# A change to a kernel

A Trainium2 kernel in raw Bass. Each change is traced through the code before it is run; then its result is given, and at the end why.

## The inputs

From the reference program:

~~~python
kernel_name = 'mk_recurrent_d1_jaxref_r2_c3c93b'
_drawn_inputs = setup_inputs
def setup_inputs(seed: int=0):
    np.random.seed(seed)
    _w = jnp.asarray
    def _L0_attn_setup():
        import jax, jax.numpy as jnp
        import numpy as np
        B, S, D, O = (8, 1024, 512, 512)
        key = jax.random.key(seed)
        k_in, k_a, k_bc = jax.random.split(key, 3)
        inputs = jax.random.normal(k_in, (B, S, D), dtype=jnp.float32)
        A = jax.random.uniform(k_a, (D,), minval=-0.99, maxval=0.99, dtype=jnp.float32)
        BC = jax.random.normal(k_bc, (D, O), dtype=jnp.float32) / D
        return {'inputs': inputs, 'A': A, 'BC': BC}
    _L0_attn_in = _L0_attn_setup()
    def _L0_ffn_setup():
        import jax, jax.numpy as jnp
        import numpy as np
        B, S, H, E = (2, 4096, 512, 8)
        SCALE = 0.5
        key = jax.random.key(seed)
        k1, k2 = jax.random.split(key)
        x = jax.random.normal(k1, (B, S, H), dtype=jnp.float32)
        gate_w = jax.random.normal(k2, (E, H), dtype=jnp.float32) * 0.02
        coeff = SCALE * (1.0 + 0.05 * jnp.arange(E, dtype=jnp.float32))
        expert_w = coeff[:, None, None] * jnp.eye(H, dtype=jnp.float32)
        return {'x': x, 'gate_w': gate_w, 'expert_w': expert_w}
    _L0_ffn_in = _L0_ffn_setup()
    _d = {'L0_attn_inputs': _L0_attn_in['inputs'], 'L0_attn_A': _L0_attn_in['A'], 'L0_attn_BC': _L0_attn_in['BC'], 'L0_ffn_gate_w': _L0_ffn_in['gate_w'], 'L0_ffn_expert_w': _L0_ffn_in['expert_w']}
    _x0 = _d['L0_attn_inputs']
    _d['L0_attn_inputs'] = jax.random.normal(jax.random.fold_in(jax.random.key(seed), 1), (4, 2048, 512), dtype=_x0.dtype)
    del _x0
    return _d
def setup_inputs(seed=0):
    import zlib
    import numpy as np
    out = dict(_drawn_inputs(seed))
    spreads = {}
    factors = {}
    for name, (base, spread) in spreads.items():
        noise = np.random.default_rng([zlib.crc32(name.encode()), seed]).standard_normal(out[name].shape)
        drawn = base * np.exp(spread * noise) if base else spread * noise
        out[name] = jnp.asarray(drawn.astype(out[name].dtype))
    for name, factor in factors.items():
        out[name] = (out[name] * factor).astype(out[name].dtype)
    return out
~~~

## The kernel

This version passes the check below. Parts that the changes do not touch are left out, as marked.

~~~python
from contextlib import ExitStack
import numpy as np
import concourse.bass as bass
from concourse import mybir
ALU = mybir.AluOpType
ACT = mybir.ActivationFunctionType
AX = mybir.AxisListType
F32 = mybir.dt.float32
F32R = mybir.dt.float32r
BF16 = mybir.dt.bfloat16
I32 = mybir.dt.int32
P = 128
EPS = 1e-5
def bass_recurrent_routed(nc, x_in, a_in, bc_in, gate_in, expert_in, out):
    BATCH, SEQ, D = x_in.shape
    E = gate_in.shape[0]
    O = bc_in.shape[1]
    TOKENS = BATCH * SEQ
    CH = D // P
    TPG = 2
    GT = TPG * P
    GROUPS = TOKENS // GT
    GPB = SEQ // GT
    BLOCKS = E * CH
    TILES = TOKENS // P + E - 1
    XR = 4
    WR = 2
    RR = 6
    OR = 3
    LOOPS = TILES // RR - 1
    PAD = 16
    ROW = D + O + PAD
    LINE = 8
    COLS = P // CH
    TROWS = E * TOKENS // P + 8
    FILL = 320
    PLANNED = -(-TILES // 16) * 16
    LATE = 1
    FIRST = 3
    SPLIT = 2
    TAIL = GROUPS - 3
    SIDE = 2
    Q = 32
    LAST = (GROUPS - 1) % 2
    EMPTY = TOKENS
    assert D == O and BLOCKS == GROUPS and CH == 4 and WR == 2 and GPB % 4 == 0 and GROUPS % 4 == 0
    rows = nc.dram_tensor("token_rows", (TOKENS, ROW), F32).ap()
    table = nc.dram_tensor("slot_table", (TROWS, P * LINE), I32).ap()
    table_flat = table.rearrange("r (q w) -> (r q) w", w=LINE)
    table_fill = table.rearrange("r q -> (r q)").rearrange("(p n f) -> p n f", p=P, f=FILL)
    x_flat = x_in.rearrange("b s d -> (b s) d")
    x_g = x_flat.rearrange("(g t p) d -> g p t d", p=P, t=TPG)
    rows_g = rows.rearrange("(g t p) d -> g p t d", p=P, t=TPG)
    out_flat = out.rearrange("b s d -> (b s) d")
    w_e = expert_in.rearrange("e (f i r) (j q) -> e f j r i q", i=CH, r=Q, q=P)
    with ExitStack() as ctx:
        def sb(name, shape, dt):
            return ctx.enter_context(nc.sbuf_tensor(name, shape, dt))
        def sem(name):
            return ctx.enter_context(nc.semaphore(name))
# ... lines 61 to 68 left out
        SIZES = {"x": XR * TPG * D, "hs": 2 * CH * GT, "s": 2 * TPG * (O + PAD), "w": WR * D}
        work = sb("work", [P, sum(SIZES.values())], F32)
        at = dict(zip(SIZES, np.cumsum([0, *SIZES.values()]).tolist()))
        def part(start, *shape):
            flat = work[:, start:start + int(np.prod(shape))]
            names = "abcd"[:len(shape)]
            if len(shape) == 1:
                return flat
            return flat.rearrange(f"p ({' '.join(names)}) -> p {' '.join(names)}", **dict(zip(names, shape)))
        x_sb = part(at["x"], XR, TPG, D)
        hs = part(at["hs"], 2, CH, GT)
        s_out = part(at["s"], 2, TPG, O + PAD)
        w_stage = part(at["w"], WR, D)
        hs_hi = [split[:, v, 0, :].rearrange("p (c n) -> p c n", c=CH) for v in range(2)]
        hs_lo = [split[:, v, 1, :].rearrange("p (c n) -> p c n", c=CH) for v in range(2)]
        gate_raw = work[0:E, at["hs"] + CH * GT:at["hs"] + CH * GT + D]
        bc_raw = part(at["s"], CH, O)
        empty_ids = w_lo[:, BLOCKS - 2:, :].rearrange("p b d -> p (b d)")[:, 0:FILL].bitcast(I32)
# ... lines 87 to 90 left out
        slot_tok = part(plan_at, TILES).bitcast(I32)
        assert plan_at >= at["w"] and plan_at + TILES <= sum(SIZES.values())
        blk_i = part(4 * ROW, P * LINE).bitcast(I32).rearrange("p (q w) -> p q w", w=LINE)
# ... lines 94 to 96 left out
        blk_f = plan[:, 0:P]
        past = plan[0:1, P:P + TILES * E].rearrange("p (j e) -> p j e", e=E)
        e_row_f = plan[0:1, P + TILES * E:sums_at]
        def sums(i, n=1):
            return plan[:, sums_at + i * E:sums_at + (i + n) * E]
# ... lines 102 to 113 left out
        HEAD = (RR - 1, RR - 3)
# ... lines 115 to 118 left out
        before = sb("before", [P, P], BF16)
# ... lines 120 to 140 left out
        placed = sb("placed", [P, TPG, E], F32)
# ... lines 142 to 149 left out
        def bank(name, n=1):
            return ctx.enter_context(nc.psum_tensor(name, [P, n, 512], F32))
        ps_xt = bank("ps_xt", 2)
        ps_s = bank("ps_s", 4)
        ps_gate = bank("ps_gate")
        ps_w = bank("ps_w")
        xt_ps = ps_xt[:, :, :].rearrange("p a b -> p (a b)").rearrange("p (c n) -> p c n", c=CH)
        USED = (CH - 1) * COLS + E
# ... lines 158 to 164 left out
        slot_ps = ps_gate[:, 0, TPG * P:TPG * P + P]
# ... lines 166 to 184 left out
        blk_loaded = sem("blk_loaded")
# ... lines 186 to 208 left out
        hi_done = sem("hi_done")
        lo_done = sem("lo_done")
# ... lines 211 to 217 left out
        gate_step = sem("gate_step")
        onehot_ready = sem("onehot_ready")
        seen_ready = sem("seen_ready")
        rank_done = sem("rank_done")
# ... lines 222 to 231 left out
        blk_f_ready = sem("blk_f_ready")
        slot_turned = sem("slot_turned")
        slot_tok_ready = sem("slot_tok_ready")
# ... lines 235 to 243 left out
        def rounds(U, it, c, ring):
            return (U // ring) * it + c // ring
        def wait(engine, semaphore, count):
            if not (isinstance(count, int) and count <= 0):
                engine.wait_ge(semaphore, count)
        def block_of(whole, e, c):
            f = c % CH
            return whole[:, bass.ds(CH * (e + c // CH), CH), f * P:(f + 1) * P]
        @block.sync
        def _(sp):
            def load_x(it, c):
                nc.sync.dma_start(x_sb[:, c % XR], x_g[4 * it + c]).then_inc(x_loaded[c % XR], 16)
            def next_x(it, c):
                sp.wait_ge(xt_done, 4 * it + c + 1)
                load_x(it, c + XR)
            def copy_x(it, c):
                nc.sync.dma_start(rows_g[4 * it + c][:, :, 0:D], x_g[4 * it + c]).then_inc(x_copied, 16)
            def store_x(it, c):
                sp.wait_ge(x_loaded[c % XR], 16 * (rounds(4, it, c, XR) + 1))
                nc.sync.dma_start(rows_g[4 * it + c][:, :, 0:D], x_sb[:, c % XR]).then_inc(x_stored[c % XR], 16)
            def store_s(it, c):
                sp.wait_ge(s_taken, TPG * (4 * it + c + 1))
                sp.wait_ge(mv_taken, 4 * it + c + 1)
                nc.sync.dma_start(rows_g[4 * it + c][:, :, D:D + O + PAD], s_out[:, c % 2]).then_inc(s_stored[c % 2], 16)
            def load_w(it, c):
                wait(sp, wt_done, 4 * it + c - WR + 1)
                for j in range(CH):
                    nc.sync.dma_start(w_stage[Q * j:Q * (j + 1), c % WR].rearrange("r (i q) -> r i q", i=CH),
                                      w_e[it + c // CH, c % CH, j]).then_inc(w_loaded[c % WR], 16)
# ... lines 273 to 294 left out
            for c in range(GROUPS - 4, GROUPS):
# ... lines 296 to 299 left out
                if c < GROUPS - 1:
                    store_s(0, c)
            sp.wait_ge(mv_taken, GROUPS)
            for t in range(TPG):
                sp.wait_ge(s_taken, TPG * (GROUPS - 1) + t + 1)
                nc.sync.dma_start(rows_g[GROUPS - 1][:, t, D:D + O + PAD], s_out[:, LAST, t]).then_inc(s_stored[LAST], 16)
        @block.gpsimd
        def _(pool):
# ... lines 308 to 315 left out
            nc.gpsimd.iota(prio[:, :, :], [[0, TPG], [-1, E]], base=E, channel_multiplier=0,
                           allow_small_or_imprecise_dtypes=True).then_inc(const_ready, 1)
            nc.gpsimd.iota(e_base[:, :, :], [[0, TPG], [TOKENS // P, E]], base=0, channel_multiplier=0,
                           allow_small_or_imprecise_dtypes=True).then_inc(const_ready, 1)
            nc.gpsimd.iota(j_col[:, :], [[0, 1]], base=0, channel_multiplier=1,
                           allow_small_or_imprecise_dtypes=True).then_inc(const_ready, 1)
            nc.gpsimd.iota(token_id[:, :, :, :], [[GT, 2], [P, TPG], [0, LINE]], base=-2 * GT,
                           channel_multiplier=1).then_inc(const_ready, 1)
            nc.gpsimd.memset(gate_col[:, :, :], 0.0).then_inc(const_ready, 1)
            nc.gpsimd.iota(j_first[:, :], [[1, FIRST]], base=0, channel_multiplier=0,
                           allow_small_or_imprecise_dtypes=True).then_inc(const_ready, 1)
            nc.gpsimd.iota(slot_first[:, :], [[P, FIRST]], base=0, channel_multiplier=1,
                           allow_small_or_imprecise_dtypes=True).then_inc(const_ready, 1)
            nc.gpsimd.iota(j_row[:, :], [[1, TILES]], base=0, channel_multiplier=0,
                           allow_small_or_imprecise_dtypes=True).then_inc(const_ready, 1)
            pool.wait_ge(const_ready, 15)
            nc.gpsimd.affine_select(out=ident[:, :], in_=ident[:, :], compare_op=ALU.not_equal, fill=1.0,
# ... lines 333 to 335 left out
            pool.wait_ge(const_ready, 17)
            def add_identity(it, c):
                f = Q * (c % CH)
                w = w_stage[:, c % WR, 0:Q]
                diagonal = bass.AP(w.tensor, w.offset, [w.ap[0], (P + Q, CH), (1, Q)])
                pool.wait_ge(w_loaded[c % WR], 16 * CH * (rounds(4, it, c, WR) + 1))
                nc.gpsimd.tensor_tensor(diagonal, diagonal, ident[:, f:f + Q].unsqueeze(1).to_broadcast([P, CH, Q]),
                                        ALU.add).then_inc(w_ready, 1)
            def count(it, c):
                pool.wait_ge(onehot_ready, 4 * it + c + 1)
                wait(pool, rank_done, 4 * it + c)
                wait(pool, seen_ready, 4 * it + c)
                nc.gpsimd.tensor_tensor(seen[:, (c + 1) % 2], seen[:, c % 2], onehot[:, c % 2],
                                        ALU.add).then_inc(seen_ready, 1)
            def low_part(it, c):
                pool.wait_ge(hi_done, 4 * it + c + 1)
                wait(pool, s_done, TPG * (4 * it + c - 1))
                nc.gpsimd.tensor_tensor(hs_lo[c % 2], hs[:, c % 2], hs_hi[c % 2],
                                        ALU.subtract).then_inc(lo_done, 1)
            def next_ids(it, c):
                v = c % 2
                wait(pool, id_stored[v], 32 * rounds(4, it, c, 2))
                pool.wait_ge(shift_ready, 4 * it + c + 1)
                nc.gpsimd.tensor_copy(token_id[:, v, :, 1:3].bitcast(F32), mv[:, c % 4])
                nc.gpsimd.tensor_tensor(token_id[:, v, :, 0:1], token_id[:, v, :, 0:1],
                                        id_step[:, 0:1].unsqueeze(1).to_broadcast([P, TPG, 1]),
                                        ALU.add).then_inc(id_ready, 1)
            def scatter_ids(it, c):
                u = c % 4
                pool.wait_ge(table_empty, 16)
                pool.wait_ge(id_ready, 4 * it + c + 1)
                pool.wait_ge(slot_ready, 4 * it + c + 1)
                for t in range(TPG):
                    nc.gpsimd.indirect_dma_start(
                        out=table_flat, out_offset=bass.IndirectOffsetOnAxis(ap=slot_id[:, u, t:t + 1], axis=0),
                        in_=token_id[:, c % 2, t], in_offset=None,
                        bounds_check=E * TOKENS - 1, oob_is_err=False).then_inc(id_stored[c % 2], 16)
            pool.wait_ge(bc_loaded, 16)
            nc.gpsimd.tensor_copy(bc_hi[:, SIDE:], bc_raw[:, SIDE:]).then_inc(bc_last_hi, 1)
            low_part(0, 0)
            pool.wait_ge(bc_lo_done, 2)
            nc.gpsimd.memset(s_out[:, :, :, O + 2:], 0.0).then_inc(pad_ready, 1)
            next_ids(0, 0)
            add_identity(0, 0)
            def group(it, c):
                count(it, c)
                low_part(it, c + 1)
                next_ids(it, c + 1)
                scatter_ids(it, c)
                add_identity(it, c + 1)
            for c in range(TAIL):
                group(0, c)
            count(0, TAIL)
            scatter_ids(0, TAIL)
            low_part(0, TAIL + 1)
            count(0, TAIL + 1)
            next_ids(0, TAIL + 1)
            scatter_ids(0, TAIL + 1)
            next_ids(0, TAIL + 2)
            scatter_ids(0, TAIL + 2)
            add_identity(0, TAIL + 1)
            add_identity(0, TAIL + 2)
            for v in range(2):
                pool.wait_ge(id_stored[v], 32 * (GROUPS // 2))
            def first_ids(j):
                pool.wait_ge(slot2_ready, 1)
                nc.gpsimd.indirect_dma_start(
                    out=ids2[:, j], out_offset=None, in_=table_flat,
                    in_offset=bass.IndirectOffsetOnAxis(ap=slot2[:, j:j + 1], axis=0),
                    bounds_check=TROWS * P - 1, oob_is_err=False).then_inc(ids2_loaded[j], 16)
            def all_ids():
                pool.wait_ge(blk_row_ready, 1)
                pool.wait_ge(lo_done, GROUPS)
                nc.gpsimd.indirect_dma_start(
                    out=blk_i[0:PLANNED].rearrange("p q w -> p (q w)"), out_offset=None, in_=table,
                    in_offset=bass.IndirectOffsetOnAxis(ap=blk_row[0:PLANNED, 0:1], axis=0),
                    bounds_check=TROWS - 1, oob_is_err=False).then_inc(blk_loaded, 16)
            def gather(it, c):
                u = c % RR
                n = RR * it + c
                pool.wait_ge(x_copied, 16 * (XR - 1))
                for v in range(XR):
                    pool.wait_ge(x_stored[v], 16 * (GROUPS // XR - (1 if v < XR - 1 else 0)))
                if n in HEAD:
                    pool.wait_ge(xn2_ready, HEAD.index(n) + 1)
                if n < FIRST:
                    pool.wait_ge(ids2_loaded[n], 16)
                    tok = ids2[:, n, 0:1]
                else:
                    pool.wait_ge(slot_tok_ready, 1)
                    wait(pool, o_ready, n - RR + 1)
                    tok = slot_tok[:, n:n + 1]
                nc.gpsimd.indirect_dma_start(
                    out=row_sb[:, u], out_offset=None, in_=rows,
                    in_offset=bass.IndirectOffsetOnAxis(ap=tok, axis=0),
                    bounds_check=TOKENS - 1, oob_is_err=False).then_inc(row_loaded[u], 16)
            def gather_head(c):
                pool.wait_ge(lo_done, GROUPS)
                pool.wait_ge(ids2_loaded[c], 16)
                nc.gpsimd.indirect_dma_start(
                    out=head[c], out_offset=None, in_=x_flat,
                    in_offset=bass.IndirectOffsetOnAxis(ap=ids2[:, c, 0:1], axis=0),
                    bounds_check=TOKENS - 1, oob_is_err=False).then_inc(head_loaded[c], 16)
            def scatter(it, c):
                u = c % OR
                n = RR * it + c
                pool.wait_ge(slot_tok_ready, 1)
                pool.wait_ge(o_ready, n + 1)
                nc.gpsimd.indirect_dma_start(
                    out=out_flat, out_offset=bass.IndirectOffsetOnAxis(ap=slot_tok[:, n:n + 1], axis=0),
                    in_=o_sb[:, u], in_offset=None,
                    bounds_check=TOKENS - 1, oob_is_err=False).then_inc(out_stored[u], 16)
            first_ids(0)
            first_ids(1)
            gather_head(0)
            first_ids(2)
            gather_head(1)
            all_ids()
            for v in range(2):
                pool.wait_ge(s_stored[v], 16 * (GROUPS // 2 + (TPG - 1 if v == LAST else 0)))
            gather(0, 0)
            gather(0, 2)
            gather(0, 1)
            for c in range(3, RR):
                gather(0, c)
            for c in range(TILES):
                scatter(0, c)
                if c + RR < TILES:
                    gather(0, c + RR)
            for u in range(OR):
                pool.wait_ge(out_stored[u], 16 * len(range(u, TILES, OR)))
        @block.scalar
        def _(act):
            def root(it, c):
                act.wait_ge(var_ready, 4 * it + c + 1)
                wait(act, shift_ready, 4 * it + c)
                nc.scalar.activation(std2[:, :], mv[:, c % 4, :, 1], ACT.Sqrt, bias=eps_col[:, 0:1],
                                     scale=4.0).then_inc(std_ready, 1)
            def normalise(it, c, t):
                if t == 0:
                    wait(act, x_stored[c % XR], 16 * (rounds(4, it, c, XR) - (1 if c % XR < XR - 1 else 0) + 1))
                    act.wait_ge(shift_ready, 4 * it + c + 1)
                xt = x_sb[:, c % XR, t]
                nc.scalar.activation(xt, xt, ACT.Identity, bias=shift[:, c % 2, t:t + 1],
                                     scale=mv[:, c % 4, t, 1:2]).then_inc(xn_ready, 1)
            def copy_tail(it, c):
                act.wait_ge(xt_done, 4 * it + c + 1)
                wait(act, part_done, 4 * it + c)
                nc.scalar.copy(xnt[:, CH // 2:], xt_ps[:, CH // 2:]).then_inc(xnt_tail, 1)
            def copy_head(it, c):
                act.wait_ge(scan_done, CH * (4 * it + c) + CH // 2)
                nc.scalar.copy(xnt[:, :CH // 2], xt_ps[:, :CH // 2]).then_inc(xnt_head, 1)
            def copy_parts(it, c):
                act.wait_ge(part_done, 4 * it + c + 1)
                wait(act, score_done, 4 * it + c)
                nc.scalar.copy(score_sb[:, :], part_ps).then_inc(part_copied, 1)
            def high_part(it, c):
                act.wait_ge(scan_done, CH * (4 * it + c + 1))
                wait(act, s_done, TPG * (4 * it + c - 1))
                nc.scalar.copy(hs_hi[c % 2], hs[:, c % 2]).then_inc(hi_done, 1)
            def block_high(it, c):
                act.wait_ge(wt_done, 4 * it + c + 1)
                nc.scalar.copy(block_of(w_hi, it, c), w_turned).then_inc(w_hi_done, 1)
            def take_mv(it, c):
                v = c % 2
                wait(act, s_stored[v], 16 * rounds(4, it, c, 2))
                nc.scalar.copy(s_out[:, v, :, O:O + 2], mv[:, c % 4]).then_inc(mv_taken, 1)
            def take_half(it, c, t):
                v = c % 2
                act.wait_ge(s_done, TPG * (4 * it + c) + t + 1)
                nc.scalar.copy(s_out[:, v, t, 0:O], ps_s[:, 2 * v + t, :]).then_inc(s_taken, 1)
            def take_s(it, c):
                take_mv(it, c)
                for t in range(TPG):
                    take_half(it, c, t)
# ... lines 511 to 526 left out
            root(0, 2)
            def group(it, c, start=False):
                if not start:
                    block_high(0, c - 1)
                copy_tail(it, c + 1)
                copy_head(it, c + 1)
                if not start:
                    take_s(it, c - 1)
                if start:
                    copy_parts(0, 1)
                high_part(it, c + 1)
                normalise(it, c + 2, 0)
                if not start:
                    copy_parts(it, c + 1)
                normalise(it, c + 2, 1)
                root(it, c + 3)
            for c in range(TAIL):
                group(0, c, start=(c == 0))
            block_high(0, TAIL - 1)
            copy_tail(0, TAIL + 1)
            for t in range(TPG):
                normalise(0, TAIL + 2, t)
            copy_head(0, TAIL + 1)
            copy_parts(0, TAIL + 1)
            copy_tail(0, TAIL + 2)
            block_high(0, TAIL)
            high_part(0, TAIL + 1)
            take_s(0, TAIL - 1)
            copy_head(0, TAIL + 2)
            copy_parts(0, TAIL + 2)
            take_s(0, TAIL)
            high_part(0, TAIL + 2)
            take_mv(0, TAIL + 1)
            take_mv(0, TAIL + 2)
            for t in range(TPG):
                take_half(0, TAIL + 1, t)
            block_high(0, TAIL + 1)
            block_high(0, TAIL + 2)
            for t in range(TPG):
                take_half(0, TAIL + 2, t)
            act.wait_ge(root_loaded, 1)
            nc.scalar.activation(warm[:, :], eps_col[:, 0:1], ACT.Silu).then_inc(silu_loaded, 1)
            def high_x2(it, c):
                act.wait_ge(x2_done, RR * it + c + 1)
                wait(act, z_done, RR * it + c - 1)
                nc.scalar.copy(x2_hi[c % 2], x2_ps[c % 2]).then_inc(x2_hi_done, 1)
            def silu(it, c):
                act.wait_ge(z_done, RR * it + c + 1)
                wait(act, prod_done, RR * it + c - 1)
                nc.scalar.activation(g_ps[c % 2], z_ps[c % 2], ACT.Silu).then_inc(silu_done, 1)
            high_x2(0, 0)
            high_x2(0, 1)
            for c in range(TILES):
                silu(0, c)
                if c + 2 < TILES:
                    high_x2(0, c + 2)
        @block.vector
        def _(dve):
            U = GPB
            def statistics(it, c, start=False):
                if start:
                    dve.wait_ge(x_first, 16)
                else:
                    dve.wait_ge(x_loaded[c % XR], 16 * (rounds(U, it, c, XR) + 1))
                for t in range(TPG):
                    if start and t == 1:
                        dve.wait_ge(x_loaded[0], 16)
                    last = nc.vector.bn_stats(stats[:, t, :], x_sb[:, c % XR, t])
                last.then_inc(stats_done, 1)
            def variance(it, c):
                for t in range(TPG):
                    last = nc.vector.bn_aggr(mv[:, c % 4, t], stats[:, t, :])
                last.then_inc(var_ready, 1)
            def scan(it, c, between=False):
                n = U * it + c
                v = c % 2
                dve.wait_ge(xt_done, n + 1)
                wait(dve, lo_done, n - 1)
                wait(dve, scan_done, CH * n)
                for k in range(CH):
                    if k == CH // 2:
                        if between:
                            place(it, c - 1, 0)
                            place(it, c - 1, 1)
                        dve.wait_ge(xnt_tail, n + 1)
                    start = 0.0 if c % GPB == 0 else hs[:, 1 - v, k, GT - 1:GT]
                    nc.vector.tensor_tensor_scan(hs[:, v, k, :], a_col[:, k:k + 1].to_broadcast([P, GT]),
                                                 xt_ps[:, k, :], start, ALU.mult, ALU.add).then_inc(scan_done, 1)
# ... lines 615 to 636 left out
            def place(it, c, step):
                n = U * it + c
                u = c % 4
                if step == 0:
                    dve.wait_ge(rank_done, n + 1)
                    nc.vector.tensor_tensor(placed[:, :, :], rank_ps, onehot[:, c % 2], ALU.mult).then_inc(gate_step, 1)
                else:
                    dve.wait_ge(gate_step, 5 * n + 5)
                    wait(dve, id_stored[c % 2], 32 * (rounds(U, it, c, 2) - 1))
                    with nc.allow_low_precision(reason="one whole number below 2**24 and zeros: the sum is exact"):
                        nc.vector.tensor_reduce(slot_id[:, u], placed[:, :, :], AX.X, ALU.add).then_inc(slot_ready, 1)
            def route(it, c, ahead, behind=True):
                n = U * it + c
                v = c % 2
                if ahead:
                    deviation(it, c + 2, 0)
                dve.wait_ge(score_done, n + 1)
                if behind:
                    place(it, c - 1, 0)
                points = bank_score if n < 3 or n > TAIL else score
                order = bank_score if n > TAIL else ranked
                nc.vector.tensor_reduce(points[:, :, :], score_ps.rearrange("p t k e -> p t e k"), AX.X,
                                        ALU.add).then_inc(gate_step, 1)
                if behind:
                    place(it, c - 1, 1)
                dve.wait_ge(gate_step, 5 * n + 1)
                nc.vector.tensor_reduce(top[:, :], points[:, :, :], AX.X, ALU.max).then_inc(gate_step, 1)
                if ahead:
                    deviation(it, c + 2, 1)
                dve.wait_ge(gate_step, 5 * n + 2)
                for t in range(TPG):
                    last = nc.vector.scalar_tensor_tensor(order[:, t], points[:, t], top[:, t:t + 1],
                                                          prio[:, t], ALU.is_equal, ALU.mult)
                last.then_inc(gate_step, 1)
                if ahead:
                    deviation(it, c + 2, 2)
                dve.wait_ge(gate_step, 5 * n + 3)
                nc.vector.tensor_reduce(first[:, :], order[:, :, :], AX.X, ALU.max).then_inc(gate_step, 1)
                if ahead:
                    deviation(it, c + 2, 3)
                dve.wait_ge(gate_step, 5 * n + 4)
                wait(dve, rank_done, n - 1)
                wait(dve, seen_ready, n - 1)
                for t in range(TPG):
                    last = nc.vector.tensor_scalar(onehot[:, v, t], order[:, t], first[:, t:t + 1], None,
                                                   ALU.is_equal)
                last.then_inc(onehot_ready, 1)
                if ahead:
                    deviation(it, c + 2, 4)
            def turn_w(c):
                dve.wait_ge(w_ready, c + 1)
                wait(dve, w_lo_done, c)
                nc.vector.transpose(w_blocks, w_stage[:, c % WR].rearrange("p (i k r) -> p i k r", i=CH, r=Q)
                                    ).then_inc(wt_done, 1)
            def block_low(it, c):
                n = U * it + c
                dve.wait_ge(w_hi_done, n + 1)
                nc.vector.tensor_tensor(block_of(w_lo, U // CH * it, c), w_turned, block_of(w_hi, U // CH * it, c),
                                        ALU.subtract).then_inc(w_lo_done, 1)
            for c in range(2):
                statistics(0, c, start=(c == 0))
# ... lines 698 to 703 left out
            dve.wait_ge(a_loaded, 16)
            scan(0, 0)
            for step in range(5):
                deviation(0, 1, step)
            dve.wait_ge(bc_hi_done, 1)
            nc.vector.tensor_tensor(bc_lo[:, :SIDE], bc_raw[:, :SIDE], bc_hi[:, :SIDE],
                                    ALU.subtract).then_inc(bc_lo_done, 1)
            dve.wait_ge(bc_last_hi, 1)
            nc.vector.tensor_tensor(bc_lo[:, SIDE:], bc_raw[:, SIDE:], bc_hi[:, SIDE:],
                                    ALU.subtract).then_inc(bc_lo_done, 1)
            statistics(0, 2)
            dve.wait_ge(stats_done, 3)
            variance(0, 2)
            route(0, 0, False, behind=False)
            def group(it, c, start=False):
                scan(it, c + 1)
                if not start:
                    block_low(0, c - 1)
                if start:
                    for step in range(5):
                        deviation(0, 2, step)
                statistics(it, c + 3)
                dve.wait_ge(stats_done, U * it + c + 4)
                wait(dve, mv_taken, U * it + c)
                wait(dve, id_ready, U * it + c)
                dve.sem_inc(mv_free, 1)
                variance(it, c + 3)
                turn_w(c)
                route(it, c + 1, True)
            for c in range(TAIL):
                group(0, c, start=(c == 0))
            dve.wait_ge(table_empty, 16)
            scan(0, TAIL + 1)
            block_low(0, TAIL - 1)
            turn_w(TAIL)
            route(0, TAIL + 1, False)
            scan(0, TAIL + 2, between=True)
            route(0, TAIL + 2, False, behind=False)
            place(0, TAIL + 2, 0)
            nc.vector.tensor_scalar(tile_i[:, 0], count_ps, float(P - 1), None, ALU.add).then_inc(plan_step, 1)
            place(0, TAIL + 2, 1)
            def step(ins, k):
                ins.then_inc(plan_step, 1)
                dve.wait_ge(plan_step, k)
            dve.wait_ge(plan_step, 1)
            step(nc.vector.tensor_scalar(tile_i[:, 1], tile_i[:, 0], P.bit_length() - 1, None,
                                         ALU.logical_shift_right), 2)
            step(nc.vector.tensor_copy(tile_f[:, :], tile_i[:, 1]), 3)
            step(nc.vector.tensor_tensor_scan(tile_cum[:, :], ones_f[:, :], tile_f[:, :], 0.0, ALU.mult, ALU.add), 4)
            step(nc.vector.tensor_tensor(
                done2, tile_cum[:, :].unsqueeze(1).to_broadcast([P, FIRST, E]),
                j_first[:, :].unsqueeze(2).to_broadcast([P, FIRST, E]), ALU.is_le), 5)
            nc.vector.tensor_reduce(pick2[:, 0], done2, AX.X, ALU.add)
            step(nc.vector.tensor_tensor(done2_n, done2, tile_f[:, :].unsqueeze(1).to_broadcast([P, FIRST, E]),
                                         ALU.mult), 6)
            step(nc.vector.tensor_reduce(pick2[:, 1], done2_n, AX.X, ALU.add), 7)
            step(nc.vector.scalar_tensor_tensor(pick2[:, 2], pick2[:, 0], float(TOKENS // P), pick2[:, 1], ALU.mult,
                                                ALU.subtract), 8)
            nc.vector.scalar_tensor_tensor(slot2, pick2[:, 2], float(P), slot_first[:, :], ALU.mult,
                                           ALU.add).then_inc(slot2_ready, 1)
            step(nc.vector.tensor_scalar(done[:, :], tile_cum[:, :], j_col[:, 0:1], None, ALU.is_le), 9)
            nc.vector.tensor_reduce(pick[:, 0:1], done[:, :], AX.X, ALU.add)
            step(nc.vector.tensor_tensor(done_n[:, :], done[:, :], tile_f[:, :], ALU.mult), 10)
            step(nc.vector.tensor_reduce(pick[:, 1:2], done_n[:, :], AX.X, ALU.add), 11)
            step(nc.vector.tensor_scalar(pick[:, 2:3], pick[:, 0:1], float(TOKENS // P), j_col[:, 0:1],
                                         ALU.mult, ALU.add), 12)
            nc.vector.tensor_tensor(blk_row[:, :], pick[:, 2:3], pick[:, 1:2], ALU.subtract).then_inc(blk_row_ready, 1)
            step(nc.vector.tensor_tensor(
                past, tile_cum[0:1, :].unsqueeze(1).to_broadcast([1, TILES, E]),
                j_row[:, :].unsqueeze(2).to_broadcast([1, TILES, E]), ALU.is_le), 13)
            step(nc.vector.tensor_reduce(e_row_f[:, :], past, AX.X, ALU.add), 14)
            nc.vector.tensor_scalar(e_row[:, :], e_row_f[:, :], float(E - 1), None, ALU.min).then_inc(e_row_ready, 1)
            dve.wait_ge(hi_done, GROUPS)
            dve.wait_ge(lo_done, GROUPS - 1)
            nc.vector.tensor_tensor(hs_lo[LAST], hs[:, LAST], hs_hi[LAST], ALU.subtract).then_inc(lo_done, 1)
            for c in range(TAIL, GROUPS):
                block_low(0, c)
                if c + 1 < GROUPS:
                    turn_w(c + 1)
            def normalise(it, c):
                if c < SPLIT:
                    x, shift_by = head[c], ids2[:, c, 1:3].bitcast(F32)
                    dve.wait_ge(head_loaded[c], 16)
                    dve.wait_ge(s_stored[c], 16 * (GROUPS // 2 + (TPG - 1 if c == LAST else 0)))
                else:
                    x, shift_by = row_sb[:, c % RR, 0:D], row_sb[:, c % RR, D + O:D + O + 2]
                    dve.wait_ge(row_loaded[c % RR], 16 * (rounds(RR, it, c, RR) + 1))
                wait(dve, x2_done, RR * it + c - 1)
                nc.vector.tensor_scalar(xn2[:, c % 2].rearrange("p (k j q) -> p j k q", k=CH, q=Q),
                                        x.rearrange("p (j k q) -> p j k q", k=CH, q=Q),
                                        shift_by[:, 0:1], shift_by[:, 1:2],
                                        ALU.subtract, ALU.mult).then_inc(xn2_ready, 1)
            def low_x2(it, c):
                dve.wait_ge(x2_hi_done, RR * it + c + 1)
                nc.vector.tensor_tensor(x2_lo[c % 2], x2_ps[c % 2], x2_hi[c % 2],
                                        ALU.subtract).then_inc(x2_lo_done, 1)
            def product(it, c):
                dve.wait_ge(silu_done, RR * it + c + 1)
                wait(dve, out_stored[c % OR], 16 * rounds(RR, it, c, OR))
                if c < SPLIT:
                    dve.wait_ge(row_loaded[c], 16)
                nc.vector.tensor_tensor(o_sb[:, c % OR], row_sb[:, c % RR, D:D + O], g_ps[c % 2],
                                        ALU.mult).then_inc(prod_done, 1)
            def residual(it, c):
                dve.wait_ge(prod_done, RR * it + c + 1)
                nc.vector.tensor_tensor(o_sb[:, c % OR], o_sb[:, c % OR], row_sb[:, c % RR, 0:D],
                                        ALU.add).then_inc(o_ready, 1)
            def tile(it, c, ahead=3):
                if ahead >= 3:
                    normalise(it, c + 3)
                if ahead >= 2:
                    low_x2(it, c + 2)
                product(it, c)
                residual(it, c)
            normalise(0, 0)
            low_x2(0, 0)
            dve.wait_ge(blk_loaded, 16)
            nc.vector.tensor_copy(blk_f[0:PLANNED], blk_i[0:PLANNED, :, 0]).then_inc(blk_f_ready, 1)
            normalise(0, 1)
            dve.wait_ge(slot_turned, 1)
            nc.vector.tensor_copy(slot_tok[:, :], slot_ps[:, 0:TILES]).then_inc(slot_tok_ready, 1)
            low_x2(0, 1)
            normalise(0, 2)
            for c in range(TILES):
                tile(0, c, ahead=TILES - 1 - c)
        @block.tensor
        def _(pe):
            pe.wait_ge(const_ready, 17)
            def turn_x(it, c):
                wait(pe, scan_done, CH * (4 * it + c))
                wait(pe, xnt_head, 4 * it + c)
                for t in range(TPG):
                    pe.wait_ge(xn_ready, TPG * (4 * it + c) + t + 1)
                    for k in range(CH):
                        last = nc.tensor.transpose(xt_ps[:, k, t * P:(t + 1) * P],
                                                   x_sb[:, c % XR, t, k * P:(k + 1) * P], ident[:, :])
                last.then_inc(xt_done, 1)
            def score_parts(it, c, placed=False):
                pe.wait_ge(xnt_tail, 4 * it + c + 1)
                pe.wait_ge(xnt_head, 4 * it + c + 1)
                wait(pe, slot_ready, 4 * it + c - (0 if placed else 1))
                wait(pe, onehot_ready, 4 * it + c)
                for k in range(CH):
                    last = nc.tensor.matmul(part_ps[k * COLS:(k + 1) * COLS], gate_col[:, k], xnt[:, k],
                                            start=True, stop=True)
                last.then_inc(part_done, 1)
            def scores(it, c):
                pe.wait_ge(part_copied, 4 * it + c + 1)
                for t in range(TPG):
                    last = nc.tensor.transpose(turned_ps[:, t, 0:USED], score_sb[0:USED, t * P:(t + 1) * P],
                                               ident[0:USED, 0:USED])
                last.then_inc(score_done, 1)
            def ranks(it, c, counted=False):
                pe.wait_ge(onehot_ready, 4 * it + c + 1)
                wait(pe, seen_ready, 4 * it + c)
                wait(pe, slot_ready, 4 * it + c)
                nc.tensor.matmul(rank_ps, ones[:, :], e_base[:, :, :], start=True, stop=False)
                for i in range(TPG):
                    nc.tensor.matmul(rank_ps, ones[:, :], seen[:, c % 2, i].unsqueeze(1).to_broadcast([P, TPG, E]),
                                     start=False, stop=False)
                for t in range(1, TPG):
                    for i in range(t):
                        nc.tensor.matmul(rank_ps[:, t], ones[:, :], onehot[:, c % 2, i], start=False, stop=False)
                last = nc.tensor.matmul(rank_ps, before[:, :], onehot[:, c % 2], start=False, stop=True)
                if counted:
                    for i in range(TPG):
                        nc.tensor.matmul(count_ps, ones[:, :], seen[:, c % 2, i], start=(i == 0), stop=False)
                    for i in range(TPG):
                        last = nc.tensor.matmul(count_ps, ones[:, :], onehot[:, c % 2, i], start=False,
                                                stop=(i == TPG - 1))
                last.then_inc(rank_done, 1)
            def product_hi(it, c, t, first=False, part=range(CH)):
                v = c % 2
                if t == 0:
                    pe.wait_ge(hi_done, 4 * it + c + 1)
                    wait(pe, s_taken, TPG * (4 * it + c - 1))
                for k in part:
                    if first and t == 0 and k % SIDE == 0:
                        pe.wait_ge(bc_lo_done, k // SIDE + 1)
                    left = hs_hi[v][:, k, t * P:(t + 1) * P]
                    nc.tensor.matmul(ps_s[:, 2 * v + t], left, bc_hi[:, k], start=(k == 0), stop=False)
                    nc.tensor.matmul(ps_s[:, 2 * v + t], left, bc_lo[:, k], start=False, stop=False)
            def product_lo(it, c, t):
                v = c % 2
                pe.wait_ge(lo_done, 4 * it + c + 1)
                for k in range(CH):
                    last = nc.tensor.matmul(ps_s[:, 2 * v + t], hs_lo[v][:, k, t * P:(t + 1) * P], bc_hi[:, k],
                                            start=False, stop=(k == CH - 1))
                last.then_inc(s_done, 1)
            def keep_warm(idle_bank, times):
                for _ in range(times):
                    nc.tensor.transpose(idle_bank[:, 0:P], ident[:, :], ident[:, :])
# ... lines 896 to 903 left out
            pe.wait_ge(gate_ready, 1)
            score_parts(0, 0)
            scores(0, 0)
            def group(it, c, first=False):
                if first:
                    product_hi(it, c, 0, first=(c == 0))
                    turn_x(it, c + 1)
                    product_hi(it, c, 1)
                    product_lo(it, c, 0)
                    score_parts(it, c + 1)
                else:
                    turn_x(it, c + 1)
                    product_hi(it, c, 0)
                    product_hi(it, c, 1)
                    score_parts(it, c + 1)
                    product_lo(it, c, 0)
                product_lo(it, c, 1)
                scores(it, c + 1)
                ranks(it, c)
            for c in range(4):
                group(0, c, first=(c < 2))
            with pe.Fori(1, GROUPS // 4 - 1) as it:
                for c in range(4):
                    group(it, c)
            group(0, TAIL - 1)
            a, b, c = TAIL, TAIL + 1, TAIL + 2
            turn_x(0, b)
            product_hi(0, a, 0)
            ranks(0, a)
            product_lo(0, a, 0)
            score_parts(0, b)
            turn_x(0, c)
            scores(0, b)
            product_hi(0, a, 1)
            ranks(0, b)
            product_lo(0, a, 1)
            product_hi(0, b, 0, part=range(1))
            score_parts(0, c, placed=True)
            product_hi(0, b, 0, part=range(1, 2))
            scores(0, c)
            product_hi(0, b, 0, part=range(2, CH))
            product_hi(0, b, 1, part=range(1))
            ranks(0, c, counted=True)
            product_hi(0, b, 1, part=range(1, CH))
            product_lo(0, b, 0)
            product_lo(0, b, 1)
            product_hi(0, c, 0)
            product_hi(0, c, 1)
            product_lo(0, c, 0)
            product_lo(0, c, 1)
            def stay_busy(times):
                for _ in range(times):
                    nc.tensor.matmul(x2_ps[1], w_hi[:, 0, 0:P], w_hi[:, 0], start=True, stop=True)
            stay_busy(18)
            def turn_x2(it, c):
                v = c % 2
                pe.wait_ge(xn2_ready, RR * it + c + 1)
                wait(pe, x2_lo_done, RR * it + c - 1)
                for k in range(CH):
                    last = nc.tensor.transpose(x2_ps[v][:, k * P:(k + 1) * P], xn2[:, v, k * P:(k + 1) * P],
                                               ident[:, :])
                last.then_inc(x2_done, 1)
            def turn_slots():
                pe.wait_ge(blk_f_ready, 1)
                nc.tensor.transpose(slot_ps[:, 0:PLANNED], blk_f[0:PLANNED],
                                    ident[0:PLANNED, 0:PLANNED]).then_inc(slot_turned, 1)
            def expert(it, c, e):
                v = c % 2
                pe.wait_ge(x2_lo_done, RR * it + c + 1)
                wait(pe, silu_done, RR * it + c - 1)
                for k in range(CH):
                    hi, lo = x2_hi[v][:, k * P:(k + 1) * P], x2_lo[v][:, k * P:(k + 1) * P]
                    wh, wl = w_hi[:, e * CH + k], w_lo[:, e * CH + k]
                    nc.tensor.matmul(z_ps[v], hi, wh, start=(k == 0), stop=False)
                    nc.tensor.matmul(z_ps[v], hi, wl, start=False, stop=False)
                    last = nc.tensor.matmul(z_ps[v], lo, wh, start=False, stop=(k == CH - 1))
                    if isinstance(it, int) and it + c < FIRST and k == CH - 3:
                        turn_x2(0, c + 1)
                    if isinstance(it, int) and it + c == 0 and k == CH - 2:
                        turn_slots()
                last.then_inc(z_done, 1)
            def tile(it, c, ahead=True):
                e = nc.tensor.value_load(e_row[0:1, bass.ds(RR * it + c, 1)], min_val=0, max_val=E - 1)
                if ahead:
                    turn_x2(it, c + 1)
                expert(it, c, e)
            pe.wait_ge(e_row_ready, 1)
            pe.wait_ge(w_lo_done, BLOCKS)
            turn_x2(0, 0)
            stay_busy(6)
            for c in range(RR):
                tile(0, c, ahead=c >= FIRST)
            with pe.Fori(1, LOOPS) as it:
                for c in range(RR):
                    tile(it, c)
            for c in range(RR * LOOPS, TILES):
                tile(0, c, ahead=c + 1 < TILES)
_INS = ["L0_attn_inputs", "L0_attn_A", "L0_attn_BC", "L0_ffn_gate_w", "L0_ffn_expert_w"]
def kernel(**inputs):
    import numpy as _np
    import concourse.bacc as _bacc
    from concourse import mybir as _mybir
    from concourse.bass_utils import run_bass_kernel_spmd as _run
    nc = _bacc.Bacc("TRN2", target_bir_lowering=False, num_devices=1)
    arrays, args = {}, []
    for name in _INS:
        a = _np.ascontiguousarray(inputs[name])
        arrays[f"in_{name}_dram"] = a
        args.append(nc.dram_tensor(f"in_{name}_dram", a.shape, _mybir.dt.from_np(a.dtype), kind="ExternalInput").ap())
    shape = inputs["L0_attn_inputs"].shape
    out = nc.dram_tensor("out_0_dram", shape, _mybir.dt.float32, kind="ExternalOutput").ap()
# ... lines 1015 to 1018 left out
~~~

## The check

Each version is built for the chip and then run in the instruction-level simulator with its race detector on. The run must end, and the outputs must be finite and agree with the reference within bounds. A version can fail by a data race, a semaphore race, a deadlock, NaN or inf, wrong values, a read of memory that it has not written, or a refusal by the build. The simulator fills memory that was never written with NaN and refuses most reads of bytes that still belong to an earlier tile. The race detector takes semaphore waits and drains, with what follows from them, as order. Queue order serves between TensorE's matmuls and transposes, except in the row-tile case below; on another engine it does not order a compute instruction's write after an earlier compute instruction's read, whatever the distance. It also counts as data races, when nothing orders them, two engines on one PSUM bank and 32-partition quadrant, reads included; two matmuls from different row tiles of one tiling mode into one bank and quadrant; and two Pool instructions in which different Q7 cores both read or both write the same 16 partitions, the cores being counted from each operand's start partition. A wait on an engine's compute instruction covers its earlier compute instructions. Most reads of SBUF or PSUM bytes last written under another tensor's name are refused, padding included.

## Change 1, to the kernel above

~~~diff
--- before.py
+++ after.py
@@ -36,7 +36,8 @@
     FILL = 320
     PLANNED = -(-TILES // 16) * 16
     LATE = 1
-    FIRST = 3
+    FIRST = 2
+    MID = 3
     SPLIT = 2
     TAIL = GROUPS - 3
     SIDE = 2
@@ -386,14 +387,13 @@
             for c in range(TAIL):
                 group(0, c)
             count(0, TAIL)
+            next_ids(0, TAIL + 1)
+            add_identity(0, TAIL + 1)
             scatter_ids(0, TAIL)
-            low_part(0, TAIL + 1)
             count(0, TAIL + 1)
-            next_ids(0, TAIL + 1)
+            next_ids(0, TAIL + 2)
             scatter_ids(0, TAIL + 1)
-            next_ids(0, TAIL + 2)
             scatter_ids(0, TAIL + 2)
-            add_identity(0, TAIL + 1)
             add_identity(0, TAIL + 2)
             for v in range(2):
                 pool.wait_ge(id_stored[v], 32 * (GROUPS // 2))
@@ -446,11 +446,10 @@
                     in_=o_sb[:, u], in_offset=None,
                     bounds_check=TOKENS - 1, oob_is_err=False).then_inc(out_stored[u], 16)
             first_ids(0)
+            all_ids()
+            gather_head(0)
             first_ids(1)
-            gather_head(0)
-            first_ids(2)
             gather_head(1)
-            all_ids()
             for v in range(2):
                 pool.wait_ge(s_stored[v], 16 * (GROUPS // 2 + (TPG - 1 if v == LAST else 0)))
             gather(0, 0)
@@ -557,13 +556,13 @@
             take_s(0, TAIL)
             high_part(0, TAIL + 2)
             take_mv(0, TAIL + 1)
+            block_high(0, TAIL + 1)
             take_mv(0, TAIL + 2)
             for t in range(TPG):
                 take_half(0, TAIL + 1, t)
-            block_high(0, TAIL + 1)
+            take_half(0, TAIL + 2, 0)
             block_high(0, TAIL + 2)
-            for t in range(TPG):
-                take_half(0, TAIL + 2, t)
+            take_half(0, TAIL + 2, 1)
             act.wait_ge(root_loaded, 1)
             nc.scalar.activation(warm[:, :], eps_col[:, 0:1], ACT.Silu).then_inc(silu_loaded, 1)
             def high_x2(it, c):
@@ -733,11 +732,12 @@
             for c in range(TAIL):
                 group(0, c, start=(c == 0))
             dve.wait_ge(table_empty, 16)
-            scan(0, TAIL + 1)
+            scan(0, TAIL + 1, between=True)
             block_low(0, TAIL - 1)
             turn_w(TAIL)
-            route(0, TAIL + 1, False)
+            route(0, TAIL + 1, False, behind=False)
             scan(0, TAIL + 2, between=True)
+            block_low(0, TAIL)
             route(0, TAIL + 2, False, behind=False)
             place(0, TAIL + 2, 0)
             nc.vector.tensor_scalar(tile_i[:, 0], count_ps, float(P - 1), None, ALU.add).then_inc(plan_step, 1)
@@ -761,6 +761,7 @@
                                                 ALU.subtract), 8)
             nc.vector.scalar_tensor_tensor(slot2, pick2[:, 2], float(P), slot_first[:, :], ALU.mult,
                                            ALU.add).then_inc(slot2_ready, 1)
+            turn_w(TAIL + 1)
             step(nc.vector.tensor_scalar(done[:, :], tile_cum[:, :], j_col[:, 0:1], None, ALU.is_le), 9)
             nc.vector.tensor_reduce(pick[:, 0:1], done[:, :], AX.X, ALU.add)
             step(nc.vector.tensor_tensor(done_n[:, :], done[:, :], tile_f[:, :], ALU.mult), 10)
@@ -768,18 +769,18 @@
             step(nc.vector.tensor_scalar(pick[:, 2:3], pick[:, 0:1], float(TOKENS // P), j_col[:, 0:1],
                                          ALU.mult, ALU.add), 12)
             nc.vector.tensor_tensor(blk_row[:, :], pick[:, 2:3], pick[:, 1:2], ALU.subtract).then_inc(blk_row_ready, 1)
+            for c in range(TAIL + 1, GROUPS):
+                dve.wait_ge(hi_done, c + 1)
+                dve.wait_ge(lo_done, c)
+                nc.vector.tensor_tensor(hs_lo[c % 2], hs[:, c % 2], hs_hi[c % 2], ALU.subtract).then_inc(lo_done, 1)
+            block_low(0, TAIL + 1)
+            turn_w(TAIL + 2)
             step(nc.vector.tensor_tensor(
                 past, tile_cum[0:1, :].unsqueeze(1).to_broadcast([1, TILES, E]),
                 j_row[:, :].unsqueeze(2).to_broadcast([1, TILES, E]), ALU.is_le), 13)
             step(nc.vector.tensor_reduce(e_row_f[:, :], past, AX.X, ALU.add), 14)
             nc.vector.tensor_scalar(e_row[:, :], e_row_f[:, :], float(E - 1), None, ALU.min).then_inc(e_row_ready, 1)
-            dve.wait_ge(hi_done, GROUPS)
-            dve.wait_ge(lo_done, GROUPS - 1)
-            nc.vector.tensor_tensor(hs_lo[LAST], hs[:, LAST], hs_hi[LAST], ALU.subtract).then_inc(lo_done, 1)
-            for c in range(TAIL, GROUPS):
-                block_low(0, c)
-                if c + 1 < GROUPS:
-                    turn_w(c + 1)
+            block_low(0, TAIL + 2)
             def normalise(it, c):
                 if c < SPLIT:
                     x, shift_by = head[c], ids2[:, c, 1:3].bitcast(F32)
@@ -815,13 +816,13 @@
                     low_x2(it, c + 2)
                 product(it, c)
                 residual(it, c)
+            dve.wait_ge(blk_loaded, 16)
+            nc.vector.tensor_copy(blk_f[0:PLANNED], blk_i[0:PLANNED, :, 0]).then_inc(blk_f_ready, 1)
+            dve.wait_ge(slot_turned, 1)
+            nc.vector.tensor_copy(slot_tok[:, :], slot_ps[:, 0:TILES]).then_inc(slot_tok_ready, 1)
             normalise(0, 0)
             low_x2(0, 0)
-            dve.wait_ge(blk_loaded, 16)
-            nc.vector.tensor_copy(blk_f[0:PLANNED], blk_i[0:PLANNED, :, 0]).then_inc(blk_f_ready, 1)
             normalise(0, 1)
-            dve.wait_ge(slot_turned, 1)
-            nc.vector.tensor_copy(slot_tok[:, :], slot_ps[:, 0:TILES]).then_inc(slot_tok_ready, 1)
             low_x2(0, 1)
             normalise(0, 2)
             for c in range(TILES):
@@ -931,7 +932,7 @@
             product_hi(0, a, 0)
             ranks(0, a)
             product_lo(0, a, 0)
-            score_parts(0, b)
+            score_parts(0, b, placed=True)
             turn_x(0, c)
             scores(0, b)
             product_hi(0, a, 1)
@@ -945,16 +946,16 @@
             product_hi(0, b, 1, part=range(1))
             ranks(0, c, counted=True)
             product_hi(0, b, 1, part=range(1, CH))
+            product_hi(0, c, 0)
+            product_hi(0, c, 1)
             product_lo(0, b, 0)
             product_lo(0, b, 1)
-            product_hi(0, c, 0)
-            product_hi(0, c, 1)
             product_lo(0, c, 0)
             product_lo(0, c, 1)
             def stay_busy(times):
                 for _ in range(times):
                     nc.tensor.matmul(x2_ps[1], w_hi[:, 0, 0:P], w_hi[:, 0], start=True, stop=True)
-            stay_busy(18)
+            stay_busy(13)
             def turn_x2(it, c):
                 v = c % 2
                 pe.wait_ge(xn2_ready, RR * it + c + 1)
@@ -977,10 +978,8 @@
                     nc.tensor.matmul(z_ps[v], hi, wh, start=(k == 0), stop=False)
                     nc.tensor.matmul(z_ps[v], hi, wl, start=False, stop=False)
                     last = nc.tensor.matmul(z_ps[v], lo, wh, start=False, stop=(k == CH - 1))
-                    if isinstance(it, int) and it + c < FIRST and k == CH - 3:
+                    if isinstance(it, int) and it + c < MID and k == CH - 3:
                         turn_x2(0, c + 1)
-                    if isinstance(it, int) and it + c == 0 and k == CH - 2:
-                        turn_slots()
                 last.then_inc(z_done, 1)
             def tile(it, c, ahead=True):
                 e = nc.tensor.value_load(e_row[0:1, bass.ds(RR * it + c, 1)], min_val=0, max_val=E - 1)
@@ -989,10 +988,12 @@
                 expert(it, c, e)
             pe.wait_ge(e_row_ready, 1)
             pe.wait_ge(w_lo_done, BLOCKS)
+            turn_slots()
+            stay_busy(5)
             turn_x2(0, 0)
             stay_busy(6)
             for c in range(RR):
-                tile(0, c, ahead=c >= FIRST)
+                tile(0, c, ahead=c >= MID)
             with pe.Fori(1, LOOPS) as it:
                 for c in range(RR):
                     tile(it, c)
~~~

### Trace

1. Hunks in order.
- Constants: FIRST 3→2, new MID=3. FIRST sizes `j_first`, `slot_first`, done2 and ids2.
- Pool tail: `low_part(30)` removed; `next_ids` and `add_identity(30)` moved (lo_done, id_ready, w_ready, id_stored).
- Pool end: `all_ids` moved up, `first_ids(2)` dropped (blk_i, ids2, head).
- ACT tail: `block_high(30)` and `block_high(31)` moved (w_turned, w_hi, w_hi_done).
- DVE tail: `place(29)` moved into `scan(30)`; `block_low(29)` moved before `route(31)`.
- DVE plan: `turn_w(30)`, low parts 30 and 31, `block_low(30)` and `turn_w(31)` interleaved; `block_low(31)` last.
- DVE start of phase two: blk_f and slot_tok before `normalise(0)`.
- PE: `placed=True` for part 30; `product_hi(31)` before `product_lo(30)`; stay_busy counts; `turn_slots` out of `expert`; MID replaces FIRST.

2. Numbers: TOKENS=8192, GROUPS=32, TAIL=29, LAST=1, TILES=71, PLANNED=80, LOOPS=10. U=8 in the DVE code, but every call passes it=0, so n=c.

3. Does lo_done still count to 32 in order? Pool runs `low_part(0)`, then 1..29 in groups 0..28, giving 30. DVE waits `lo_done >= 30`, adds one (31), waits 31, adds one (32). The two incrementers are separated by a wait. `scan(0,31)` waits for n-1=30, which Pool alone reaches, so DVE does not wait on its own later work. `product_lo(30)` needs 31, and `all_ids` and `gather_head` need 32. Counts agree.

4. The DVE low parts have no wait on s_done, which Pool's version had. Can hs_lo[0] be overwritten while `product_lo(28)` reads it? DVE waits `hi_done >= 31`; ACT's `high_part(30)` waited `s_done >= 2*29=58`, which is `product_lo(28,1)`. For c=31 it waited 60, `product_lo(29,1)`. hs itself is complete, since `high_part` waited scan_done 124 and 128. Closed by `wait(act, s_done, TPG * (4 * it + c - 1))`.

5. `place(29)` inside `scan(30)` at k=2. It waits rank_done 30. PE gets there through turn_x(30) (scan_done 120), product_hi(29,0) (hi_done 30, s_taken 56) and ranks(29) (onehot_ready 30, seen_ready 29, slot_ready 29). Group 28 provides all of them: route(29) places 28, ACT has high_part(29) and take_s(27), Pool has count(28). None needs scan(30).
gate_step: routes 0..29 give 120 and places 0..29 give 30, so 5*29+5=150 is exact. `route(30)` then expects 151 after its points, which is right with behind=False. `scan(31)` places 30 at 150+4+1=155=5*30+5.
`placed` written by place(30,0) after being read by place(29,1): DVE waits gate_step 151 between them, and the points reduction follows place(29,1), so the wait covers that read.

6. Does place(29) collide on the gate bank with PE? `score_parts(30, placed=True)` waits slot_ready 30, which follows both place(29) instructions. ACT's `copy_parts(30)` waits part_done 31, after that. Without the flag the read of rank_ps would be loose; the changed call closes it. `score_parts(31)` already has the flag and waits 31.

7. id_stored. place(29,1) waits 32*(14-1)=416 on id_stored[1]: scatters 1..25. Scatter 27 could only be issued after next_ids(27) waited for 416, so its partial increments cannot meet that wait. Pool's next_ids(30) waits 480 on semaphore 0 (scatters 0..28, 15 of them, issued); next_ids(31) waits 480 on semaphore 1 (1..29, scatter 29 now ahead of it). It ends at 512 each. next_ids(30) writes token_id slot 0 while scatter 29 reads slot 1. No overlap.

8. Could Pool's early `add_identity(30)` hang? It needs load_w(30), whose wait is wt_done 29, turn_w(28) of group 28. The SP lines that place load_w in the tail are left out. If it sits behind store_s(28), take_s(28) needs high_part(30), scan(30), copy_tail(31) and block_high(29), which need turn_w(29) with w_ready 30, already given. Behind store_s(29), take_s(29) needs product_lo(29,1), ranks(30) and seen_ready 30, and `count(29)` precedes. Neither needs the delayed Pool work. For load_w(31), even behind store_s(30): product_lo(30) needs low part 30, which DVE issues before turn_w(31), after turn_w(30). No cycle in these placements.

9. The w chain. turn_w(29): w_ready 30, w_lo_done 29. block_low(29): w_hi_done 30, from ACT's block_high(29), which stands behind copy_tail(31) (xt_done 32, part_done 31); both are reached without route(31). turn_w(30): w_lo_done 30, w_ready 31. block_high(30): wt_done 31, after high_part(31) and take_mv(30). block_low(30): w_hi_done 31. turn_w(31): w_lo_done 31. block_high(31): wt_done 32, after take_half(31,0), which needs s_done 63 from product_lo(31,0) and lo_done 32, issued earlier on DVE. block_low(31) gives w_lo_done 32. All move forward. table_empty is still awaited before block_low(28), the first write over empty_ids.

10. Do the interleaved turn_w calls hit plan bytes? The placement of `plan` and w_turned is left out. In the passing order turn_w(29)'s result stayed live through all plan steps, so w_turned is disjoint from what they write; w_stage was being loaded during them as well. plan_step values 1..14 keep their order.

11. PE: `product_hi(31)` ahead of `product_lo(30)` uses ps_s banks 2 and 3, with `product_lo(30)` on 0 and 1, so first matmuls clear different banks. It waits hi_done 32 and s_taken 60; ACT runs take_s(29) and high_part(31) before anything needing s_done 61. hi_done 32 needs s_done 60 only. Free of a cycle.

12. Phase two. Pool: first_ids(0), then all_ids (blk_row_ready, lo_done 32). blk_i spans floats 4160..5184, over hs; lo_done 32 covers its last readers, since both low parts follow the high parts. DVE waits blk_loaded, writes blk_f, waits slot_turned. PE waits e_row_ready, w_lo_done 32 and blk_f_ready, all issued earlier on DVE. No cycle. slot_ps shares ps_gate with count_ps and scores; e_row_ready covers those DVE reads, and part_copied covers ACT.

13. slot_tok now precedes normalise and its s_stored waits. Is s_out still under it? `assert plan_at >= at["w"]` puts slot_tok in w_stage, whose last read is turn_w(31); block_low(31) waited w_hi_done 32, which follows it. blk_f's bytes are not printed in full; its old place came after low_x2(0,0), so some order is lost, yet plan's neighbouring columns were already written much earlier.

14. FIRST=2: `gather(0,2)` takes slot_tok[:,2] and waits slot_tok_ready, which depends on no gather. gather(1) queues behind it harmlessly. gather(3) and gather(5) wait xn2_ready 2 and 1, fed by head data. gather(4) covers blk_i and waits slot_tok_ready, after the blk_f read. ids2 is used only for 0 and 1. Transposes x2 of tiles 1..3 come from experts 0..2 by MID, and tile 3 turns 4: none missed or doubled.

15. stay_busy(5) writes x2_ps[1] before turn_x2(1). Its readers come later, and the passing code already wrote that bank right after product_lo(31). Nothing collides.

16. No fault follows from the printed lines. The riskiest new access is DVE's place(29) read of the rank bank inside scan(30), closed by `score_parts(0, b, placed=True)`; next is hs_lo[0] written by DVE, closed through hi_done 31. What remains open is the unseen placement of plan and the SP tail. The forecast is a pass.

Verdict before the run: it passes the check (chance of passing: 80 in 100).

### Result

The version passed the check. It also gave the right result on a Trainium2 chip.

## Why change 1 passed

A near version failed with a data race:

~~~text
PsumBankConflict: PSUM bank conflict (core 0): PE WRITE(ps_gate) and the earlier DVE READ(ps_gate) both use PSUM bank 6, partitions 0-31, and nothing orders them: the earlier instruction is DVE instruction #738 and engine PE is only synchronized with DVE instructions through #737.
Prior Instruction I-4947 : DVE TensorTensor wait:S[rank_done]>=30 out=[dt.float32@placed_set:[[16, 128], [1, 16]]] in=[dt.float32@ps_gate_set+104:[[512, 128], [1, 16]], dt.bfloat16@onehot_set+16:[[32, 128], [1, 16]]] op=AluOpType.mult  update:S[gate_step]++1
[cut]
~~~

From that version to this one:

~~~diff
--- before.py
+++ after.py
@@ -933,5 +933,5 @@
             ranks(0, a)
             product_lo(0, a, 0)
-            score_parts(0, b)
+            score_parts(0, b, placed=True)
             turn_x(0, c)
             scores(0, b)
~~~

This version calls `scan(0, TAIL + 1, between=True)`, so place(29) reads `rank_ps` halfway through scan 30, before `score_done` reaches 31. PE's next writes to `ps_gate` are the matmuls of `score_parts(0, b, placed=True)`. Its `wait(pe, slot_ready, 4 * it + c - (0 if placed else 1))` asks for 30. The thirtieth `slot_ready` comes from place(29, 1), which first waits for `gate_step` 150, so the rank read is finished.

The near version lacks the flag and asks only for 29, which place(28) gives. The message prints the unordered reader: a DVE TensorTensor with `wait:S[rank_done]>=30`, in `ps_gate`, against a PE write. That reader is place(29, 0). The message does not print the PE instruction; it is likely the first part matmul of group 30. PE was synchronized through #737 and the read is #738.

In the passing kernel place(29) ran inside `route(0, TAIL + 1, False)`, after `dve.wait_ge(score_done, n + 1)`, hence after part 30 and its transposes, so 29 was enough there. The bank and quadrant rule stands in the message and on the Trainium skill's PSUM page, which calls such an overlap a hardware error with wrong reads. The near version on a chip: not run.

The trace in hindsight. The forecast was right. Step 6 decided it: it compared the moved rank read with `score_parts(30, placed=True)` and named the exact loose read that the near version then showed; step 5 supplied the counts 150, 151 and 155, which recount correctly. Step 8 rested on guessed places of the SP loads, step 10 on the unseen placement of `plan` and `w_turned`, and step 13 on bytes of `blk_f` not printed in full. The pass settles these for the simulator: no deadlock and no reported race. The separate chip run gave the right result. It does not show which SP placement is the real one.

To carry over. When a read of a PSUM bank is moved earlier or later relative to another engine's writes in that bank, recount the wait before that engine's next write so that it covers the moved read.
